# A change to a kernel

A Trainium2 kernel in raw Bass. Each change is traced through the code before it is run; then its result is given, and at the end why.

## The inputs

From the reference program:

~~~python
kernel_name = 'mk_macaron_d1_jaxref_r4_f77b80'
~~~

The reference program's inputs, by name, type and shape:

~~~text
L0_attn_x: float32 [2, 4096, 256]
L0_attn_Wq: float32 [256, 256]
L0_attn_bq: float32 [256]
L0_attn_Wk: float32 [256, 256]
L0_attn_bk: float32 [256]
L0_attn_Wv: float32 [256, 256]
L0_attn_bv: float32 [256]
L0_attn_Wo: float32 [256, 256]
L0_attn_bo: float32 [256]
L0_ffn_mix_kernel: float32 [3, 256]
L0_ffn_W1: float32 [9, 256, 64]
L0_ffn_b1: float32 [9, 64]
L0_ffn_W2: float32 [9, 64, 256]
L0_ffn_b2: float32 [9, 256]
L0_ffn_Wo1: float32 [256, 64]
L0_ffn_bo1: float32 [64]
L0_ffn_Wo2: float32 [64, 9]
L0_ffn_bo2: float32 [9]
L0_ffn_gamma: float32 [256]
L0_ffn_beta: float32 [256]
~~~

## The kernel

This version passes the check below. Parts that the changes do not touch are left out, as marked.

~~~python
import concourse.bass as bass
from concourse import mybir
from contextlib import ExitStack
F32 = mybir.dt.float32
F16 = mybir.dt.float16
BF16 = mybir.dt.bfloat16
ALU = mybir.AluOpType
ACT = mybir.ActivationFunctionType
AX = mybir.AxisListType
P = 128
B, S, D = 2, 4096, 256
NP, DM = 9, 64
DC = D // P
TT = 512
SUB = TT // P
NTT = B * S // TT
NT = S // TT
HC = (DM + NP * DM) // P
EPS = 1e-5
XS = 64.0
WS = 64.0
# ... lines 22 to 29 left out
STATS, ROWS, MIX, ROUTE, HIDDEN = 6, 5, 3, 2, 1
FIRST = ROUTE + 1
GROUPS = ((0, 2), (2, 2), (4, 1))
GROUP_OF = (0, 0, 1, 1, 2)
LAST = HC - 1
XBUF = 3
MASK_LOADS = 3
def macaron(nc, x, Wq, bq, Wk, bk, Wv, bv, Wo, bo, mix, W1, b1, W2, b2, Wo1, bo1, Wo2, bo2,
# ... lines 38 to 45 left out
    with ctx:
        def sb(name, shape, dt=F32):
            return ctx.enter_context(nc.sbuf_tensor(name, shape, dt))
        def sem(name):
            return ctx.enter_context(nc.semaphore(name))
        def cols(a, at, n):
            return a[:, bass.ds(at, n)]
# ... lines 53 to 84 left out
        square = f2.take(SUB * D, BF16)
        hm = f2.take((HC + 1) * TT)
        hhi = f2.take(2 * HC * TT, F16)
        hlo = f2.take(2 * HC * TT, F16)
# ... lines 89 to 111 left out
        w2_hi = sb("w2_hi", [P, HC, D], F16)
        w2_lo = sb("w2_lo", [P, HC, D], F16)
        w2_last = sb("w2_last", [P, D])
# ... lines 115 to 119 left out
        b1c = sb("b1c", [P, HC])
        bo1c = sb("bo1c", [DM, 1])
        kmix = sb("kmix", [P, DC, 3])
        gamma_b = sb("gamma_b", [P, D])
# ... lines 124 to 129 left out
        half = sb("half", [P, SUB])
# ... lines 131 to 137 left out
        w2_mean = sb("w2_mean", [P, HC])
        y_sq = sb("y_sq", [P, SUB])
        y_var = sb("y_var", [P, SUB])
        y_rstd = sb("y_rstd", [P, SUB])
        st = sb("st", [P, SETS, SUB, 6])
        x2_st = sb("x2_st", [P, NTT * SUB * 6])
# ... lines 144 to 150 left out
        PS = ctx.enter_context(nc.psum_tensor("PS", [P, 8, TT], F32))
        H_BANKS = 3
        ps_h, ps_o, ps_n = PS[:, 0:H_BANKS, :], PS[:, 4:6, :], PS[:, 6:8, :]
        ps_route = PS[:, 3, 0:SUB * 16].rearrange("p (u e) -> p u e", u=SUB)[:, :, 0:NP]
        ps_oh = PS[:, 3, TT // 2:].bitcast(F16)
        ps_s, ps_u, ps_x = PS[:, 0:4, :], PS[:, 4:6, :], PS[:, 6:8, :]
        waited = sem("waited")
        weights_in, w2_in, w2_cleared = sem("weights_in"), sem("w2_in"), sem("w2_cleared")
        attention_weights_in = sem("attention_weights_in")
        pool_const, fold_step, folded, woT_psum = sem("pool_const"), sem("fold_step"), sem("folded"), sem("woT_psum")
        fold_sums_done, wqk_hi_done, fold_done = sem("fold_sums_done"), sem("wqk_hi_done"), sem("fold_done")
        woT_done, wqk_psum, wvo_psum = sem("woT_done"), sem("wqk_psum"), sem("wvo_psum")
        x_in = [sem(f"x_in{i}") for i in range(NT)]
        kmix_ready, w1_step, w2_step = sem("kmix_ready"), sem("w1_step"), sem("w2_step")
        w1_ready, w2_ready = sem("w1_ready"), sem("w2_ready")
        n_stat, n_var, n_eps, n_rstd, n_neg, n_shift, n_done = (
            sem("n_" + s) for s in ("stat", "var", "eps", "rstd", "neg", "shift", "done"))
        a_stat, a_var, a_eps, a_rstd, a_neg, a_part, a_shift, a_done = (
            sem("a_" + s) for s in ("stat", "var", "eps", "rstd", "neg", "part", "shift", "done"))
        nT_psum, nT_done, edges_set = sem("nT_psum"), sem("nT_done"), sem("edges_set")
        xa_done, mix_part, mix_done = sem("xa_done"), sem("mix_part"), sem("mix_done")
        xhi_done, xlo_done = sem("xhi_done"), sem("xlo_done")
        h0_psum, h_psum, hb_done, tanh_done = sem("h0_psum"), sem("h_psum"), sem("hb_done"), sem("tanh_done")
        route_psum, route_step, oh_done = sem("route_psum"), sem("route_step"), sem("oh_done")
        ohT_psum, ohT_done, oh_stored, mask_in = sem("ohT_psum"), sem("ohT_done"), sem("oh_stored"), [sem("mask_in0"), sem("mask_in1")]
        hm_done, hhi_done, hlo_done = sem("hm_done"), sem("hhi_done"), sem("hlo_done")
# ... lines 177 to 182 stand in the diff
        maxT_psum, maxrow_psum = sem("maxT_psum"), sem("maxrow_psum")
        sub_done, exp_done, phi_done, plo_done = sem("sub_done"), sem("exp_done"), sem("phi_done"), sem("plo_done")
        u_hi_done, wvo_step = sem("u_hi_done"), sem("wvo_step")
        pv_done, u_done, out_psum, rden_done = sem("pv_done"), sem("u_done"), sem("out_psum"), sem("rden_done")
        a_in = sem("a_in")
        f_in = [sem(f"f_in{i}") for i in range(EARLY)]
        f_stat, f_var, f_eps, f_rstd, f_neg, f_shift, f_scaled = (
            sem("f_" + s) for s in ("stat", "var", "eps", "rstd", "neg", "shift", "scaled"))
        a_rows = [sem(f"a_rows{i}") for i in range(EARLY)]
        xr_in, x2_done, x2_stored = sem("xr_in"), sem("x2_done"), sem("x2_stored")
        x2_sums, x1_sums = sem("x2_sums"), sem("x1_sums")
# ... lines 194 to 232 left out
        def dram_tile(a, i):
            return a[bass.ds(i, 1)].rearrange("a p u d -> p (a u) d")
        def last_step(j):
            return is_int(j, NT - 1)
        def ahead_key_bank(t):
            return 2 if t % 2 == 0 else 0
        AHEAD_KEYS = 3
        LATE_BANK = 4
        last_banks = PS[:, 4:6, :]
        AHEAD_ROWS = 2
        def over_steps(eng, step):
            for j in range(3):
                step(j)
            with eng.Fori(3, NT - 3) as j:
                step(j)
            for j in range(NT - 3, NT):
                step(j)
        def over_pairs(eng, j, pair):
            if isinstance(j, int) and j < 2:
                return
# ... lines 253 to 256 left out
            elif not is_int(j, 2):
                with eng.Fori(1, j - 1) as m:
                    pair(m)
        def use(ph, t):
            return ph * NTT + t
        def on(t):
            return 0 <= t < NTT
        def rows_on(ph, t):
            return on(t) and not (ph == 1 and t < AHEAD_ROWS)
        def mix_on(ph, t):
            return on(t) and not (ph == 1 and t == 0)
        def x_rows(t):
            return cols(X, t % NT * SUB * D, SUB * D)
        def n_rows(t):
            return cols(N, t % NT * SUB * D, SUB * D)
        def loads(ph, t):
            return (ph * (NTT // NT) + t // NT + 1) - (1 if ph == 1 and t % NT < EARLY else 0)
# ... lines 274 to 276 left out
            return FIRST_SET + t if early(ph, t) else t % 2
        def counted(ph, t):
            return ph * (NTT - EARLY) + t
        def first_of(ph, t):
            k = t - (NTT - EARLY)
            return [k] if ph == 0 and 0 <= k < EARLY else []
        def out_banks(t):
# ... lines 284 to 289 stand in the diff
        assert FIRST_SET + EARLY == SETS
        FOLD = NTT - ROWS
        h_order = []
        for ph in range(2):
            for t in turns():
                h_order += [(use(ph, t + HIDDEN), c) for c in range(1, HC)] if on(t + HIDDEN) else []
                h_order += [(use(ph, t + FIRST), 0)] if on(t + FIRST) else []
        h_bank = {x: i % H_BANKS for i, x in enumerate(h_order)}
        h_before = {x: h_order[i - H_BANKS] if i >= H_BANKS else None for i, x in enumerate(h_order)}
        def chunk(a, t, c, n=1):
            return cols(a, (t % 2 * HC + c) * TT, n * TT)
        def whole(ph, c):
            return c == LAST
        def groups_before(ph, t):
            return use(ph, t) * (len(GROUPS) - 1)
        def masked_chunk(t, c, n=1):
            return cols(hm, (c + (t % 2 if c == LAST else 0)) * TT, n * TT)
        @block.sync
        def _(sp):
            def load(dst, src, landed, columns=False):
                sp.dma_start(dst, src, allow_slow_non_contiguous=columns).then_inc(landed, 16)
            def load_weights():
# ... lines 312 to 319 left out
                load(b1_s[:, 1:HC], b1_f[DM:].rearrange("(c p) -> p c", p=P), weights_in, columns=True)
# ... lines 321 to 324 left out
                w2_v = w2_s.rearrange("p (c d) -> p c d", c=HC)
                sp.wait_ge(w2_cleared, 1)
# ... lines 327 to 329 left out
                load(gamma_b[:, :], gamma.partition_broadcast(P), w2_in)
                load(beta_b[:, :], beta.partition_broadcast(P), w2_in)
            def load_attention_weights():
                landed = attention_weights_in
                sp.wait_ge(w1_ready, 1)
# ... lines 335 to 341 left out
            def ffn(ph, src, dst):
                def load_rows(t):
                    sp.dma_start(rows4(x_rows(t)), dram_tile(src, t)).then_inc(x_in[t % NT], 16)
                def spread(t):
                    g = use(ph, t)
                    there, m = oh_d[t % 2], chunk(mask, t, 0, HC).rearrange("p (c s) -> p c s", c=HC)
                    sp.wait_ge(ohT_done, g + 1)
                    if g >= 2:
                        sp.wait_ge(mask_in[g % 2], 16 * MASK_LOADS * (g // 2))
                    sp.dma_start(there, oh_t[:, :]).then_inc(oh_stored, 16)
                    if g >= 2:
                        sp.wait_ge(hm_done, HC * (g - 1))
                    sp.wait_ge(edges_set, 2 * ph + 1)
                    sp.wait_ge(oh_stored, 16 * (g + 1))
                    sp.dma_start(m[DM:P, :, :], there[0::2, :].unsqueeze(0).to_broadcast([DM, HC, TT]))\
                        .then_inc(mask_in[g % 2], 16)
                    sp.dma_start(m[0:DM, 1:, :], there[1::2, :].unsqueeze(0).to_broadcast([DM, HC - 1, TT]))\
                        .then_inc(mask_in[g % 2], 16)
                    sp.dma_start(m[0:NP, 0, :], there).then_inc(mask_in[g % 2], 16)
                def store(t):
                    g = use(ph, t)
                    sp.wait_ge(x1_done, g + 1)
# ... lines 364 to 369 stand in the diff
                        load_weights()
                for t in turns():
                    if on(t + ROUTE):
# ... lines 373 to 379 stand in the diff
                        if on(t - 1 + NT):
                            load_rows(t - 1 + NT)
                        elif ph == 0 and t - 1 + NT - NTT < EARLY:
                            load_first(x1_t, 0, [t - 1 + NT - NTT])
            def load_first(src, i, tiles):
                for t in tiles:
                    sp.dma_start(rows4(rows_in[t]), dram_tile(src, i + t)).then_inc(f_in[t], 16)
            def attention(b):
                def load_keys(t):
                    sp.dma_start(rows4(rows_in[t]), dram_tile(x1_t, b * NT + t)).then_inc(a_in, 16)
                def load_residual(j, rows=xr):
                    s = b * NT + j
                    if rows is xr:
                        sp.wait_ge(x2_stored, 16 * (s - 1 if is_int(j, NT - 1) else s) + 1)
                    sp.dma_start(rows4(rows), dram_tile(x1_t, s)).then_inc(xr_in, 16)
                def store(j, rows=xr):
                    s = b * NT + j
                    sp.wait_ge(x2_sums, SUB * s + SUB)
                    sp.dma_start(dram_tile(x2_t, s), rows4(rows)).then_inc(x2_stored, 16)
                sp.wait_ge(stored, 16 * NTT)
                sp.wait_ge(x2_stored, 16 * (b * NT) + 1)
# ... lines 401 to 404 left out
                for t in range(EARLY + 1, NT):
                    sp.wait_ge(aT_lo, DC * (b * NT + t) + DC)
                    sp.wait_ge(a_lo, b * NT + t)
# ... lines 408 to 410 left out
                with sp.Fori(NT - EARLY, NT - 3) as j:
                    store(j)
                    load_residual(j + 1)
                sp.wait_ge(aT_lo, DC * (b * NT + NT) + DC)
                sp.wait_ge(a_lo, b * NT + NT)
                sp.wait_ge(xr_in, 16 * (b * NT + NT - 2))
                load_residual(NT - 2, xr_beside)
                first = (x1_t, (b + 1) * NT) if b + 1 < B else (x2_t, 0)
                sp.wait_ge(pv_done, blocks(sp, b, NT - 1, 0) + SUB)
                load_first(*first, range(EARLY - 1))
                store(NT - 3)
                sp.wait_ge(xr_in, 16 * (b * NT + NT - 1))
                load_residual(NT - 1)
                sp.wait_ge(pv_done, blocks(sp, b, NT - 1, 1) + SUB)
                load_first(*first, range(EARLY - 1, EARLY))
                store(NT - 2, xr_beside)
                if b == B - 1:
                    sp.wait_ge(pv_done, blocks(sp, b, NT - 1, 2) + SUB)
                    for t in range(EARLY, NT):
                        sp.dma_start(rows4(x_rows(t)), dram_tile(x2_t, t)).then_inc(x_in[t % NT], 16)
                store(NT - 1)
            sp.sem_inc(x2_stored, 1)
            ffn(0, x_t, x1_t)
# ... lines 434 to 440 stand in the diff
            g.memset(th[DM:DM + 1, :], 1.0).then_inc(pool_const, 1)
            pool.wait_ge(pool_const, 1)
            g.memset(ident[:, :], 0.0).then_inc(pool_const, 1)
            g.memset(tri[:, :], 0.0).then_inc(pool_const, 1)
            g.memset(half[:, :], -0.5).then_inc(pool_const, 1)
            for e in range(NP):
                g.memset(prio[:, :, e:e + 1], float(NP - e)).then_inc(pool_const, 1)
# ... lines 448 to 452 left out
            def inverse_root(var_ready, eps_done, rstd_done, i, value, scale=1.0):
                wait_apart(pool, var_ready, value)
                g.tensor_scalar(veps[:, i, :], mv[:, i, :, 1], scale ** -2, EPS * scale ** -2, ALU.mult, ALU.add)\
                    .then_inc(eps_done, 1)
                pool.wait_ge(eps_done, value)
                g.tensor_tensor(rstd[:, i, :], veps[:, i, :], half[:, :], ALU.pow).then_inc(rstd_done, 1)
            def norm_scale(value, i, sems, scale=1.0):
                var_ready, eps_done, rstd_done, neg_done, shift_done = sems
                inverse_root(var_ready, eps_done, rstd_done, i, value, scale)
                g.tensor_scalar(neg[:, i, :], mv[:, i, :, 0], -1.0, None, ALU.mult).then_inc(neg_done, 1)
                wait_apart(pool, neg_done, value)
                pool.wait_ge(rstd_done, value)
                g.tensor_tensor(shift[:, i, :], neg[:, i, :], rstd[:, i, :], ALU.mult).then_inc(shift_done, 1)
            def ffn(ph):
                def result_scale(t):
                    k = use(ph, t)
                    pool.wait_ge(sq_done, k + 1)
                    g.tensor_scalar(y_var[:, :], y_sq[:, :], 1.0 / D, EPS, ALU.mult, ALU.add).then_inc(r_eps, 1)
                    pool.wait_ge(r_eps, k + 1)
                    if k >= 1:
                        pool.wait_ge(scaled_done, k)
                    g.tensor_tensor(y_rstd[:, :], y_var[:, :], half[:, :], ALU.pow).then_inc(r_rstd, 1)
                def residual(t):
                    k = use(ph, t)
                    if ph == 0 and t == 0:
                        pool.wait_ge(w2_ready, 1)
                    pool.wait_ge(n_done, k + 1)
                    if t < NTT - 1:
# ... lines 481 to 490 stand in the diff
                        if k >= 2:
                            pool.wait_ge(n_done, k - 1)
                        norm_scale(counted(ph, t + STATS) + 1, rows_set(ph, t + STATS),
                                   (n_var, n_eps, n_rstd, n_neg, n_shift))
                    elif first_of(ph, t):
                        first_scales(0, first_of(ph, t))
                for t in turns():
                    turn(t)
            def attention(b):
                def key_scale(t, i):
# ... lines 501 to 503 left out
                    norm_scale(value, i, (a_var, a_eps, a_rstd, a_neg, a_part), scale=XS)
                    wait_apart(pool, a_part, value)
                    g.tensor_scalar(shift[:, i, :], shift[:, i, :], XS * BETA, None, ALU.add).then_inc(a_shift, 1)
# ... lines 507 to 510 left out
                if b == 0:
                    pool.wait_ge(x1_done, NTT)
# ... lines 513 to 519 left out
            def first_scales(n, tiles):
                for t in tiles:
                    value, i = n * EARLY + t + 1, FIRST_SET + t
                    norm_scale(value, i, (f_var, f_eps, f_rstd, f_neg, f_shift))
                    g.tensor_scalar(key_rstd[:, t, :], rstd[:, i, :], XS, None, ALU.mult)
                    wait_apart(pool, f_shift, value)
                    g.tensor_scalar(key_shift[:, t, :], shift[:, i, :], XS, XS * BETA, ALU.mult, ALU.add)\
# ... lines 527 to 532 left out
        def _(dve):
            v = nc.vector
            v.memset(w2_s[:, 0:D], 0.0).then_inc(w2_cleared, 1)
            def prepare_first():
                w1h, w1l = (w[:, :, :].rearrange("p a b -> p (a b)") for w in (w1_hi, w1_lo))
                dve.wait_ge(weights_in, 16 * W1_LOADS)
                v.tensor_scalar(kmix[:, :, :], kmix[:, :, :], XS, None, ALU.mult).then_inc(kmix_ready, 1)
                v.tensor_scalar(w1h, w1_s, WS, None, ALU.mult).then_inc(w1_step, 1)
                v.tensor_scalar(b1c[:, 1:HC], b1_s[:, 1:HC], XS * WS, None, ALU.mult)
                v.tensor_scalar(b1c[DM:P, 0:1], b1_s[DM:P, 0:1], XS * WS, None, ALU.mult)
# ... lines 543 to 545 left out
                v.scalar_tensor_tensor(out=w1l, in0=w1_s, scalar=WS, in1=w1h, op0=ALU.mult, op1=ALU.subtract)\
                    .then_inc(w1_ready, 1)
                dve.wait_ge(kmix_ready, 1)
            def prepare_second():
                w2h, w2l = (w[:, :, :].rearrange("p a b -> p (a b)") for w in (w2_hi, w2_lo))
                dve.wait_ge(w2_in, 16 * W2_LOADS)
                v.tensor_reduce(w2_mean[:, :], w2_s.rearrange("p (c d) -> p c d", c=HC), AX.X, ALU.add)\
                    .then_inc(w2_step, 1)
                v.tensor_scalar(gamma_b[:, :], gamma_b[:, :], 0.5, None, ALU.mult)
                v.tensor_scalar(beta_b[:, :], beta_b[:, :], 0.5, None, ALU.mult)
                dve.wait_ge(w2_step, 1)
                v.tensor_scalar(w2_mean[:, :], w2_mean[:, :], -1.0 / D, None, ALU.mult).then_inc(w2_step, 1)
# ... lines 558 to 563 left out
                v.tensor_scalar(w2h, w2_s, WS, None, ALU.mult).then_inc(w2_step, 1)
# ... lines 565 to 567 left out
            def fold_offsets():
# ... lines 569 to 575 left out
                v.scalar_tensor_tensor(out=off_s[:, 0:3 * DC], in0=off_s[:, 0:3 * DC], scalar=-1.0 / D,
                                       in1=bqkv_s[:, 0:3 * DC], op0=ALU.mult, op1=ALU.add).then_inc(fold_step, 1)
            def fold_products():
# ... lines 579 to 589 left out
                v.tensor_scalar(wvo_hi[:, :, 0:D], wvo_f, WS, None, ALU.mult).then_inc(wvo_step, 1)
# ... lines 591 to 625 left out
            def mixed_before(ph, t, c):
                dve.wait_ge(xa_done, DC * use(ph, t) + c + 1)
                v.scalar_tensor_tensor(out=cols(xm, c * TT, TT), in0=cols(nT, c * NTC + t % NT * TT, TT),
                                       scalar=kmix[:, c, 0:1], in1=cols(xm, c * TT, TT), op0=ALU.mult, op1=ALU.add)\
                    .then_inc(mix_part, 1)
            def mixed_behind(ph, t, c):
                if t % NT < NT - 1:
                    dve.wait_ge(nT_done, use(ph, t) + 2)
                dve.wait_ge(mix_part, DC * use(ph, t) + c + 1)
                v.scalar_tensor_tensor(out=cols(xm, c * TT, TT), in0=cols(nT, c * NTC + t % NT * TT + 2, TT),
                                       scalar=kmix[:, c, 2:3], in1=cols(xm, c * TT, TT), op0=ALU.mult, op1=ALU.add)\
                    .then_inc(mix_done, 1)
            def mixed_low(ph, t):
                at = use(ph, t) % XBUF * DC * TT
                dve.wait_ge(xhi_done, use(ph, t) + 1)
                v.tensor_tensor(cols(xlo, at, DC * TT), xm, cols(xhi, at, DC * TT), ALU.subtract)\
                    .then_inc(xlo_done, 1)
            nT_edges = nT.rearrange("p (c s) -> p c s", c=DC)
            def set_beginnings():
                v.memset(nT_edges[:, :, 0:1], 0.0)
                v.memset(hb[0:DM, :], XS * WS)
                v.memset(chunk(mask, 0, 0)[0:DM, :], 0.0)
                v.memset(chunk(mask, 1, 0)[0:DM, :], 0.0).then_inc(edges_set, 1)
            def result_scaled(ph, t):
                dve.wait_ge(r_rstd, use(ph, t) + 1)
                for u in range(SUB):
                    at = cols(n_rows(t), u * D, D)
                    ins = v.scalar_tensor_tensor(out=at, in0=at, scalar=y_rstd[:, u:u + 1], in1=gamma_b[:, :],
                                                 op0=ALU.mult, op1=ALU.mult)
                ins.then_inc(scaled_done, 1)
            def result_added(ph, t):
                dve.wait_ge(xb_done, use(ph, t) + 1)
                dve.wait_ge(scaled_done, use(ph, t) + 1)
                v.tensor_tensor(n_rows(t), n_rows(t), x_rows(t), ALU.add).then_inc(x1_done, 1)
            def ffn(ph):
# ... lines 661 to 664 left out
                def input_sum(t, u):
# ... lines 666 to 670 left out
                    ins = v.bn_stats(st[:, rows_set(ph, t), u, :], cols(x_rows(t), u * D, D))
                    if u == SUB - 1:
                        ins.then_inc(n_stat, 1)
                def input_moments(t):
# ... lines 675 to 678 left out
                    dve.wait_ge(x2_sums, SUB * NTT)
                    dve.wait_ge(n_shift, n - 1)
                    for u in range(SUB):
                        ins = v.bn_aggr(mv[:, rows_set(ph, t), u, :], sums_at(t, u))
                    ins.then_inc(n_var, 1)
                def result(t):
                    dve.wait_ge(o_psum, use(ph, t) + 1)
# ... lines 686 to 691 stand in the diff
                        ins = v.bn_stats(sums_at(t, u), cols(n_rows(t), u * D, D))
                    ins.then_inc(x1_sums, 1)
                def route(t, step):
                    k = 4 * use(ph, t)
                    if step == 0:
                        dve.wait_ge(route_psum, use(ph, t) + 1)
                        v.tensor_reduce(r_max[:, :], ps_route, AX.X, ALU.max).then_inc(route_step, 1)
# ... lines 699 to 702 left out
                    if step == 2:
                        dve.wait_ge(route_step, k + 2)
                        v.tensor_tensor(r_pr[:, :, :], r_eq[:, :, :], prio[:, :, :], ALU.mult).then_inc(route_step, 1)
# ... lines 706 to 712 left out
                def masked(t, c):
                    g = use(ph, t)
                    at = masked_chunk(t, c)
                    if c in (0, 2) and t >= 1:
                        dve.wait_ge(hlo_done, groups_before(ph, t - 1) + GROUP_OF[c] + 1)
                    if c == LAST and g >= 2:
                        dve.wait_ge(o_psum, g - 1)
                    if c == 0:
                        dve.wait_ge(mask_in[g % 2], 16 * MASK_LOADS * (g // 2 + 1))
                        dve.wait_ge(hb_done, g + 1)
                        v.tensor_tensor(at, cols(hb, t % 2 * TT, TT), chunk(mask, t, 0), ALU.mult).then_inc(hm_done, 1)
                    else:
                        dve.wait_ge(h_psum, (HC - 1) * g + c)
                        v.scalar_tensor_tensor(out=at, in0=ps_h[:, h_bank[g, c], :], scalar=b1c[:, c:c + 1],
                                               in1=chunk(mask, t, c), op0=ALU.add, op1=ALU.mult).then_inc(hm_done, 1)
                def masked_low(t, i):
                    c, n = GROUPS[i]
                    dve.wait_ge(hhi_done, groups_before(ph, t) + i + 1)
                    v.tensor_tensor(chunk(hlo, t, c, n), masked_chunk(t, c, n), chunk(hhi, t, c, n), ALU.subtract)\
                        .then_inc(hlo_done, 1)
                def turn(t):
                    here, choice, mix, last = on(t + HIDDEN), on(t + ROUTE), mix_on(ph, t + MIX), on(t - 1)
                    rows = on(t + STATS) and not early(ph, t + STATS)
                    if ph == 0 and t == -MIX:
                        prepare_first()
                    if last:
                        result(t - 1)
# ... lines 740 to 776 left out
                    elif first_of(ph, t):
                        first_stats(first_of(ph, t))
                    if last and not left_over(ph, t - 1):
                        result_scaled(ph, t - 1)
                    if here:
                        masked_low(t + HIDDEN, 1)
                        if not whole(ph, LAST):
                            masked_low(t + HIDDEN, 2)
                    if last and not left_over(ph, t - 1):
                        result_added(ph, t - 1)
                        if ph == 0 and 0 <= t - 1 - NT < EARLY:
                            added_sums(t - 1)
                    if ph == 0 and t == -ROUTE:
# ... lines 790 to 797 stand in the diff
                    n = b * (NT - EARLY) + t - EARLY
                    dve.wait_ge(a_in, 16 * n + 16)
                    if not isinstance(t, int) or t > EARLY:
                        dve.wait_ge(a_shift, n)
                    row_sums(rows_in[NT - 1], 0, i, a_stat)
                    row_moments(i, a_stat, a_var, n + 1)
                def key_row(t, u, b=b):
# ... lines 805 to 808 left out
                    ins = v.tensor_scalar(cols(rows, u * D, D), cols(rows, u * D, D), key_rstd[:, t, u:u + 1],
                                          key_shift[:, t, u:u + 1], ALU.mult, ALU.add)
# ... lines 811 to 815 left out
                def keyT_low(t, c, bank, b=b):
                    dve.wait_ge(aT_hi, DC * (b * NT + t) + c + 1)
                    v.tensor_tensor(cols(KT_lo, c * S + t * TT, TT), PS[:, bank + c, :],
# ... lines 819 to 822 left out
                def q_low(j, c, b=b):
                    dve.wait_ge(q_hi_done, DC * (b * NT + j) + c + 1)
                    at = (j & 1) * (DC * TT) + c * TT
                    v.scalar_tensor_tensor(out=cols(q_lo, at, TT), in0=ps_x[:, c, :], scalar=QS / (XS * WS),
                                           in1=cols(q_hi, at, TT), op0=ALU.mult, op1=ALU.subtract)\
                        .then_inc(spare_free[c], 1)
                def score_max(j, m, i, diagonal, before, ring_m):
                    n = before + i
                    lo = i * P if diagonal else 0
                    at = ring_m + i * TT + lo
                    dve.wait_ge(abs_done, n + SUB + 1)
                    if diagonal:
                        v.tensor_tensor(cols(ring, at, P), cols(ring, at, P), tri[:, :], ALU.add)\
                            .then_inc(tri_done, 1)
                        dve.wait_ge(tri_done, SUB * (b * NT + j) + i + 1)
                    if isinstance(m, int) and m == 0 and i == 0:
                        v.tensor_copy(run_max[:, :], cols(ring, at, TT)).then_inc(max_done, 1)
                    else:
                        dve.wait_ge(max_done, n)
                        v.tensor_tensor(run_max[:, lo:], run_max[:, lo:], cols(ring, at, TT - lo), ALU.max)\
                            .then_inc(max_done, 1)
                def shifted(i, diagonal, ring_n):
                    lo = i * P if diagonal else 0
                    at = ring_n + i * TT + lo
                    v.tensor_tensor(cols(ring, at, TT - lo), cols(ring, at, TT - lo), max_row[:, lo:], ALU.subtract)\
# ... lines 848 to 853 left out
                def weighted_low(j):
                    dve.wait_ge(u_hi_done, b * NT + j + 1)
                    v.scalar_tensor_tensor(out=U_lo, in0=ps_u.rearrange("p c s -> p (c s)"), scalar=US, in1=U_hi,
                                           op0=ALU.mult, op1=ALU.subtract).then_inc(u_done, 1)
                def output(s, u, rows=xr):
                    banks = last_banks if is_int(s, NTT - 1) else ps_x
# ... lines 860 to 864 left out
                    v.scalar_tensor_tensor(out=cols(rows, u * D, D), in0=banks[:, u % 2, 0:D],
                                           scalar=rden[:, u:u + 1], in1=cols(rows, u * D, D),
                                           op0=ALU.mult, op1=ALU.add).then_inc(x2_done, 1)
# ... lines 868 to 1019 left out
                if b == B - 1:
                    weighted_low(NT - 1)
                    for u in range(SUB):
                        output(NTT - 1, u)
                        if u >= 1:
                            output_sums(NTT - 1, u - 1, xr)
                    output_sums(NTT - 1, SUB - 1, xr)
# ... lines 1027 to 1031 left out
        def _(act):
# ... lines 1033 to 1035 left out
            def normalised(ph, t):
                g, i = use(ph, t), rows_set(ph, t)
# ... lines 1038 to 1044 left out
                if t >= NT:
                    act.wait_ge(stored, 16 * (g - NT + 1))
                elif ph == 1 and t == EARLY:
                    act.wait_ge(x2_stored, 16 * NTT + 1)
                for u in range(SUB):
                    ins = a.activation(cols(n_rows(t), u * D, D), cols(x_rows(t), u * D, D), ACT.Identity,
                                       bias=shift[:, i, u:u + 1], scale=rstd[:, i, u:u + 1])
                ins.then_inc(n_done, 1)
            def transposed(ph, t):
                act.wait_ge(nT_psum, use(ph, t) + 1)
                a.activation(nT_v[:, :, bass.ds(t % NT * TT + 1, TT)], ps_n, ACT.Copy).then_inc(nT_done, 1)
            def middle(ph, t):
                g = use(ph, t)
                act.wait_ge(nT_done, g + 1)
# ... lines 1059 to 1063 left out
            def x_high(ph, t):
                g = use(ph, t)
                act.wait_ge(mix_done, DC * g + DC)
                if g >= XBUF:
                    act.wait_ge(h_psum, (HC - 1) * (g - XBUF + 1))
                a.activation(cols(xhi, g % XBUF * DC * TT, DC * TT), xm, ACT.Copy).then_inc(xhi_done, 1)
            def squares(ph, t):
                g = use(ph, t)
                act.wait_ge(y_done, g + 1)
                if g >= 1:
                    act.wait_ge(r_eps, g)
# ... lines 1075 to 1080 stand in the diff
                for u in range(SUB):
                    at = cols(rows_in[t], u * D, D)
                    ins = a.activation(at, at, ACT.Identity, bias=key_shift[:, t, u:u + 1], scale=key_rstd[:, t, u:u + 1])
                ins.then_inc(a_rows[t], 1)
            def ffn(ph):
                def scores(t):
                    g = use(ph, t)
# ... lines 1088 to 1091 left out
                    a.activation(th[0:DM, :], h[0:DM, :], ACT.Tanh, bias=bo1c[:, :], scale=1.0 / (XS * WS))\
                        .then_inc(tanh_done, 1)
                    if g >= 2:
                        act.wait_ge(hm_done, HC * (g - 2) + 1)
                    a.activation(cols(hb, t % 2 * TT, TT)[DM:P, :], h[DM:P, :], ACT.Identity, bias=b1c[DM:P, 0:1])\
                        .then_inc(hb_done, 1)
                def one_hot(t):
                    g = use(ph, t)
# ... lines 1100 to 1102 left out
                    a.activation(oh_t[:, :], ps_oh[0:NP, 0:TT], ACT.Copy, scale=1.0 / WS).then_inc(ohT_done, 1)
                def masked_high(t, i):
                    g = use(ph, t)
                    c, n = GROUPS[i]
                    if g >= 2 and i == 0:
                        act.wait_ge(o_psum, g - 1)
                    act.wait_ge(hm_done, HC * g + c + n)
                    a.activation(chunk(hhi, t, c, n), masked_chunk(t, c, n), ACT.Copy).then_inc(hhi_done, 1)
                def fold_sums():
                    act.wait_ge(attention_weights_in, 16 * ATTENTION_LOADS)
                    for i in range(3 * DC):
                        ins = a.activation(cols(wqkv_s, i * D, D), cols(wqkv_s, i * D, D), ACT.Copy,
                                           accum_out=off_s[:, i:i + 1])
# ... lines 1116 to 1122 left out
                def fold_woT():
                    act.wait_ge(woT_psum, 1)
                    a.activation(wo_t, PS[:, 6, :], ACT.Copy).then_inc(woT_done, 1)
                def fold_wqk_high():
                    act.wait_ge(wqk_psum, 1)
                    a.activation(wqk_hi[:, :, :].rearrange("p c d -> p (c d)"), PS[:, 7, :], ACT.Copy, scale=WS)\
# ... lines 1129 to 1137 left out
                def turn(t):
                    here, choice, mix, last = on(t + HIDDEN), on(t + ROUTE), mix_on(ph, t + MIX), on(t - 1)
                    if ph == 0 and t == -MIX:
                        act.wait_ge(kmix_ready, 1)
                    if ph == 0 and t == -ROUTE:
                        act.wait_ge(w1_ready, 1)
                    if choice:
                        scores(t + ROUTE)
                    if mix:
                        middle(ph, t + MIX)
# ... lines 1148 to 1154 stand in the diff
                    if choice:
                        one_hot(t + ROUTE)
                    if mix:
                        x_high(ph, t + MIX)
                    if here:
                        masked_high(t + HIDDEN, 0)
                        masked_high(t + HIDDEN, 1)
                        if not whole(ph, LAST):
# ... lines 1163 to 1167 left out
                for t in turns():
                    turn(t)
            def attention(b):
# ... lines 1171 to 1196 left out
                def keyT_high(t, c, bank, b=b):
                    act.wait_ge(aT_psum, DC * (b * NT + t) + c + 1)
                    a.activation(cols(KT_hi, c * S + t * TT, TT), PS[:, bank + c, :], ACT.Copy)\
# ... lines 1200 to 1206 left out
                def q_high(j, c, b=b):
                    act.wait_ge(q_psum, DC * (b * NT + j) + c + 1)
                    a.activation(cols(q_hi, (j & 1) * (DC * TT) + c * TT, TT), ps_x[:, c, :], ACT.Copy,
                                 scale=QS / (XS * WS)).then_inc(q_hi_done, 1)
                def absolute(i, diagonal, before, ring_m):
                    lo = i * P if diagonal else 0
                    act.wait_ge(s_psum, before + i + 1)
                    a.activation(cols(ring, ring_m + i * TT + lo, TT - lo), ps_s[:, i, lo:], ACT.Abs,
                                 scale=1.0 / (QS * XS * D ** 0.5)).then_inc(abs_done, 1)
# ... lines 1216 to 1314 left out
                if b == 0:
# ... lines 1316 to 1318 left out
                    act.wait_ge(stored, 16 * (NTT - 2))
# ... lines 1320 to 1353 left out
        def _(pe):
            t_ = nc.tensor
            def split_product(dst, pairs, start, stop, skip=False):
                last = 3 * len(pairs) - 1
                n = 0
                for (w_h, w_l), (x_h, x_l) in pairs:
                    for w, xx in ((w_h, x_h), (w_h, x_l), (w_l, x_h)):
                        ins = t_.matmul(dst, w, xx, start=start and n == 0, stop=stop and n == last,
                                        skip_group_check=skip)
                        n += 1
                return ins
# ... lines 1365 to 1368 left out
            def fold_transposes():
                pe.wait_ge(attention_weights_in, 16 * ATTENTION_LOADS)
                pe.wait_ge(nT_done, NTT)
# ... lines 1372 to 1376 left out
            def fold_products():
# ... lines 1378 to 1385 left out
                for d in range(DC):
                    for c in range(DC):
                        ins = t_.matmul(PS[:, 6, d * D:(d + 1) * D], wv_f[:, c * D + d * P:c * D + (d + 1) * P],
# ... lines 1389 to 1392 left out
            def transposed(ph, t):
                g = use(ph, t)
                pe.wait_ge(n_done, g + 1)
                if g >= 1:
                    pe.wait_ge(nT_done, g)
                for c in range(DC):
                    ins = transpose_rows(ps_n[:, c, :], n_rows(t), c)
                ins.then_inc(nT_psum, 1)
            def hidden(ph, t, c):
                g = use(ph, t)
# ... lines 1403 to 1407 left out
                elif before:
                    pe.wait_ge(hm_done, HC * before[0] + before[1] + 1)
                x_at = g % XBUF * DC * TT
                split_product(ps_h[:, h_bank[g, c], :],
# ... lines 1412 to 1414 left out
            def ffn(ph):
                def route(t):
                    pe.wait_ge(tanh_done, use(ph, t) + 1)
                    for u in range(SUB):
                        ins = t_.matmul(ps_route[:, u, :], th[:, u * P:(u + 1) * P], wo2[:, :], start=True, stop=True)
                    ins.then_inc(route_psum, 1)
                def choice(t):
                    pe.wait_ge(oh_done, use(ph, t) + 1)
                    if use(ph, t) >= 1:
                        pe.wait_ge(ohT_done, use(ph, t))
                    for u in range(SUB):
                        ins = t_.transpose(ps_oh[0:NP, u * P:(u + 1) * P], oh[:, u, :], ident16[:, :])
                    ins.then_inc(ohT_psum, 1)
                def path(t, c):
                    g = use(ph, t)
                    if c == 0 and t == NTT - 1:
                        pe.wait_ge(nT_done, g + 1)
                        pe.wait_ge(fold_done, 1)
                    elif c == 0 and g >= 1:
                        pe.wait_ge(y_done, g)
                        if ph == 1 and t == 0:
                            pe.wait_ge(x2_done, SUB * NTT)
                    if whole(ph, c):
                        pe.wait_ge(hm_done, HC * g + c + 1)
                    else:
                        pe.wait_ge(hlo_done, groups_before(ph, t) + GROUP_OF[c] + 1)
                    rows, high, low = masked_chunk(t, c), chunk(hhi, t, c), chunk(hlo, t, c)
                    for u in range(SUB):
                        dst = out_banks(t)[:, u // 2, (u % 2) * D:(u % 2 + 1) * D]
                        if whole(ph, c):
                            ins = t_.matmul(dst, cols(rows, u * P, P), w2_last[:, :], start=False, stop=True,
                                            skip_group_check=True)
                        else:
                            ins = split_product(dst, [((cols(high, u * P, P), cols(low, u * P, P)),
                                                       (w2_hi[:, c, :], w2_lo[:, c, :]))],
# ... lines 1450 to 1456 stand in the diff
                    if choose:
                        route(t + ROUTE)
                    if second:
                        hidden(ph, t + HIDDEN, 1)
                    if here:
                        path(t, 0)
                    if second:
# ... lines 1464 to 1488 left out
                for t in turns():
                    turn(t)
            def attention(b):
                def keys(t, c, bank, b=b):
                    rows_wait(pe, b, t)
                    transpose_rows(PS[:, bank + c, :], rows_in[t if isinstance(t, int) else NT - 1], c)\
# ... lines 1495 to 1497 left out
                def query(j, k, c):
                    pe.wait_ge(spare_free[c], k + 1)
                    split_product(ps_x[:, c, :],
# ... lines 1501 to 1503 left out
                def scores(before, m, i, q, diagonal):
                    lo = i * P if diagonal else 0
                    pe.wait_ge(abs_done, before + i + 1)
                    at = m * TT + i * P
                    split_product(ps_s[:, i, lo:],
                                  [((cols(KT_hi, d * S + at, P), cols(KT_lo, d * S + at, P)),
                                    (cols(q_hi, q + lo + d * TT, TT - lo), cols(q_lo, q + lo + d * TT, TT - lo)))
                                   for d in range(DC)], True, True).then_inc(s_psum, 1)
                def values(before, m, i, diagonal):
                    lo = i * P if diagonal else 0
                    pe.wait_ge(plo_done, before + i + 3)
                    at = (m * SUB + i) * D
                    for c in range(DC):
                        ins = split_product(ps_u[:, c, lo:],
                                            [((cols(KV_hi, at + c * P, P), cols(KV_lo, at + c * P, P)),
                                              (p_hi[:, i * TT + lo:(i + 1) * TT], p_lo[:, i * TT + lo:(i + 1) * TT]))],
                                            is_int(m, 0) and i == 0, i == SUB - 1, skip=True)
# ... lines 1521 to 1649 left out
                if b == 0:
                    pe.wait_ge(y_done, NTT - 1)
# ... lines 1652 to 1654 left out
                    pe.wait_ge(y_done, NTT)
# ... lines 1656 to 1714 left out
~~~

## The check

Each version is built for the chip and then run in the instruction-level simulator with its race detector on. The run must end, and the outputs must be finite and agree with the reference within bounds. A version can fail by a data race, a semaphore race, a deadlock, NaN or inf, wrong values, a read of memory that it has not written, or a refusal by the build. The simulator fills memory that was never written with NaN and refuses most reads of bytes that still belong to an earlier tile.

## Change 1, to the kernel above

~~~diff
--- before.py
+++ after.py
@@ -177,6 +177,9 @@
         o_psum, y_done, sq_done, r_eps, r_rstd = (sem("o_psum"), sem("y_done"), sem("sq_done"), sem("r_eps"),
                                                   sem("r_rstd"))
         scaled_done, xb_done, x1_done, stored = sem("scaled_done"), sem("xb_done"), sem("x1_done"), sem("stored")
+        last_psum, last_y, last_sq, last_eps = sem("last_psum"), sem("last_y"), sem("last_sq"), sem("last_eps")
+        last_rstd, last_scaled, last_added = sem("last_rstd"), sem("last_scaled"), sem("last_added")
+        last_stored = [sem(f"last_stored{u}") for u in range(SUB)]
         a_hi, a_lo, aT_psum, aT_hi, aT_lo = sem("a_hi"), sem("a_lo"), sem("aT_psum"), sem("aT_hi"), sem("aT_lo")
         q_psum, q_hi_done, spare_free = sem("q_psum"), sem("q_hi_done"), [sem("spare_free0"), sem("spare_free1")]
         s_psum, abs_done, tri_done, max_done = sem("s_psum"), sem("abs_done"), sem("tri_done"), sem("max_done")
@@ -284,6 +287,8 @@
             return ps_n if t == NTT - 1 else ps_o
         def left_over(ph, t):
             return ph == 0 and t >= NTT - 2
+        def by_rows(ph, t):
+            return ph == 1 and t == NTT - 1
         def turns():
             return range(-STATS, NTT + 1)
         FIRST_SET = 2
@@ -364,6 +369,11 @@
                     if g >= 1:
                         sp.wait_ge(stored, 16 * g)
                     sp.dma_start(dram_tile(dst, t), rows4(n_rows(t))).then_inc(stored, 16)
+                def store_by_rows(t):
+                    for u in range(SUB):
+                        sp.wait_ge(last_added, u + 1)
+                        sp.dma_start(dram_tile(dst, t)[:, u, :],
+                                     cols(n_rows(t), u * D, D)).then_inc(last_stored[u], 16)
                 for t in range(NT) if ph == 0 else ():
                     load_rows(t)
                     if t == 2:
@@ -373,7 +383,9 @@
                         spread(t + ROUTE)
                     if ph == 0 and t == 1:
                         load_attention_weights()
-                    if on(t - 1):
+                    if on(t - 1) and by_rows(ph, t - 1):
+                        store_by_rows(t - 1)
+                    elif on(t - 1):
                         store(t - 1)
                         if ph == 1 and t == 1:
                             sp.wait_ge(x2_stored, 16 * NTT + 1)
@@ -434,7 +446,9 @@
             for b in range(B):
                 attention(b)
             ffn(1, x2_t, out_t)
-            sp.wait_ge(stored, 16 * 2 * NTT)
+            sp.wait_ge(stored, 16 * (2 * NTT - 1))
+            for u in range(SUB):
+                sp.wait_ge(last_stored[u], 16)
         @block.gpsimd
         def _(pool):
             g = nc.gpsimd
@@ -481,10 +495,23 @@
                         pool.wait_ge(hm_done, HC * (k + 1) + 1)
                     g.tensor_tensor(rows4(x_rows(t)), rows4(x_rows(t)),
                                     beta_b[:, :].unsqueeze(1).to_broadcast([P, SUB, D]), ALU.add).then_inc(xb_done, 1)
+                def row_scales():
+                    pool.wait_ge(scaled_done, 2 * NTT - 1)
+                    for u in range(SUB):
+                        pool.wait_ge(last_sq, u + 1)
+                        g.tensor_scalar(y_var[:, u:u + 1], y_sq[:, u:u + 1], 1.0 / D, EPS, ALU.mult, ALU.add)\
+                            .then_inc(last_eps, 1)
+                        pool.wait_ge(last_eps, u + 1)
+                        g.tensor_tensor(y_rstd[:, u:u + 1], y_var[:, u:u + 1], half[:, u:u + 1], ALU.pow)\
+                            .then_inc(last_rstd, 1)
                 def turn(t):
-                    if on(t - 1):
+                    if t == NTT - 1:
+                        residual(t)
+                    if on(t - 1) and by_rows(ph, t - 1):
+                        row_scales()
+                    elif on(t - 1):
                         result_scale(t - 1)
-                    if on(t):
+                    if on(t) and t < NTT - 1:
                         residual(t)
                     if on(t + STATS) and not early(ph, t + STATS):
                         k = use(ph, t + STATS)
@@ -686,6 +713,29 @@
                     v.scalar_tensor_tensor(out=n_rows(t), in0=out_banks(t).rearrange("p a b -> p (a b)"),
                                            scalar=1.0 / (XS * WS), in1=n_rows(t), op0=ALU.mult, op1=ALU.add)\
                         .then_inc(y_done, 1)
+                def row_result(t, u):
+                    dve.wait_ge(last_psum, u + 1)
+                    at = cols(n_rows(t), u * D, D)
+                    v.scalar_tensor_tensor(out=at, in0=out_banks(t)[:, u // 2, (u % 2) * D:(u % 2 + 1) * D],
+                                           scalar=1.0 / (XS * WS), in1=at, op0=ALU.mult, op1=ALU.add)\
+                        .then_inc(last_y, 1)
+                def row_added(t, u):
+                    at = cols(n_rows(t), u * D, D)
+                    dve.wait_ge(last_rstd, u + 1)
+                    v.scalar_tensor_tensor(out=at, in0=at, scalar=y_rstd[:, u:u + 1], in1=gamma_b[:, :],
+                                           op0=ALU.mult, op1=ALU.mult).then_inc(last_scaled, 1)
+                    dve.wait_ge(last_scaled, u + 1)
+                    v.tensor_tensor(at, at, cols(x_rows(t), u * D, D), ALU.add).then_inc(last_added, 1)
+                def last_turns(t):
+                    result(t - 1)
+                    for u in range(SUB - 1):
+                        row_result(t, u)
+                    result_scaled(ph, t - 1)
+                    result_added(ph, t - 1)
+                    row_result(t, SUB - 1)
+                    dve.wait_ge(xb_done, use(ph, t) + 1)
+                    for u in range(SUB):
+                        row_added(t, u)
                 def added_sums(t):
                     dve.wait_ge(x1_done, t + 1)
                     for u in range(SUB):
@@ -790,8 +840,10 @@
                         prepare_second()
                     if ph == 0 and t == FOLD:
                         fold_offsets()
-                for t in turns():
+                for t in turns() if ph == 0 else turns()[:-2]:
                     turn(t)
+                if ph == 1:
+                    last_turns(NTT - 1)
             def attention(b):
                 s_last = b * NT - 1
                 def key_stats(t, i):
@@ -1075,6 +1127,12 @@
                 for u in range(SUB):
                     ins = a.activation(cols(square, u * D, D), cols(n_rows(t), u * D, D), ACT.Square, accum_out=y_sq[:, u:u + 1])
                 ins.then_inc(sq_done, 1)
+            def row_squares(t):
+                act.wait_ge(r_eps, use(1, t))
+                for u in range(SUB):
+                    act.wait_ge(last_y, u + 1)
+                    a.activation(cols(square, u * D, D), cols(n_rows(t), u * D, D), ACT.Square,
+                                 accum_out=y_sq[:, u:u + 1]).then_inc(last_sq, 1)
             def first_key_rows(t):
                 act.wait_ge(f_scaled, t + 1)
                 act.wait_ge(f_in[t], 16)
@@ -1148,7 +1206,9 @@
                     if ph == 0 and t == NTT - 1:
                         first_key_rows(0)
                         first_key_rows(1)
-                    if last and not (ph == 0 and t == NTT):
+                    if last and by_rows(ph, t - 1):
+                        row_squares(t - 1)
+                    elif last and not (ph == 0 and t == NTT):
                         squares(ph, t - 1)
                     if rows_on(ph, t + ROWS):
                         normalised(ph, t + ROWS)
@@ -1450,7 +1510,23 @@
                                                 c == 0 and u % 2 == 0, c == LAST, skip=True)
                     if c == HC - 1:
                         ins.then_inc(o_psum, 1)
+                def path_by_rows(t):
+                    g = use(ph, t)
+                    pe.wait_ge(nT_done, g + 1)
+                    pe.wait_ge(hlo_done, groups_before(ph, t) + len(GROUPS) - 1)
+                    pe.wait_ge(hm_done, HC * g + HC)
+                    for u in range(SUB):
+                        dst = out_banks(t)[:, u // 2, (u % 2) * D:(u % 2 + 1) * D]
+                        for c in range(LAST):
+                            split_product(dst, [((cols(chunk(hhi, t, c), u * P, P), cols(chunk(hlo, t, c), u * P, P)),
+                                                 (w2_hi[:, c, :], w2_lo[:, c, :]))],
+                                          c == 0 and u % 2 == 0, False, skip=True)
+                        t_.matmul(dst, cols(masked_chunk(t, LAST), u * P, P), w2_last[:, :], start=False, stop=True,
+                                  skip_group_check=True).then_inc(last_psum, 1)
                 def turn(t):
+                    if by_rows(ph, t):
+                        path_by_rows(t)
+                        return
                     here, second, choose = on(t), on(t + HIDDEN), on(t + ROUTE)
                     if ph == 0 and t == 0:
                         pe.wait_ge(w2_ready, 1)
~~~

### Trace

1. Hunks in order.
 - Semaphores: `last_psum`, `last_y`, `last_sq`, `last_eps`, `last_rstd`, `last_scaled`, `last_added` and four `last_stored[u]`.
 - `by_rows(ph, t)`: true only for ph 1, t = 15 (NTT = 16), so g = 31.
 - Sync: `store_by_rows` sends four [128, 256] rows out of `n_rows(15)`. The final waits become `stored` ≥ 16·31 plus 16 on each `last_stored[u]`.
 - Pool: `row_scales` works on columns of `y_var`, `y_rstd`, `y_sq`. `residual(15)` moves ahead of `result_scale(14)`, in both phases.
 - Vector: `row_result`, `row_added`, `last_turns`. Phase 1 drops turns 15 and 16.
 - Scalar: `row_squares` writes columns of `square` and `y_sq`.
 - Tensor: `path_by_rows` writes `out_banks(15)` = `ps_n` = PS banks 6 and 7, row by row. Turn 15 of phase 1 returns afterwards.

2. Counts of the old semaphores. `o_psum` now ends at 31. The last `result` is `result(14)`, which waits for `use(1,14)+1` = 31. Other printed waits are `g - 1` ≤ 30. `y_done`, `sq_done`, `r_eps`, `r_rstd`, `scaled_done` and `x1_done` also end at 31. `pool.wait_ge(scaled_done, 2 * NTT - 1)` asks for 31 and `act.wait_ge(r_eps, use(1, t))` asks for 31. Tile 30's store feeds `stored` to 16·31. All are reachable.

3. Dropped vector turns. `turns()` is -6..16, and `[:-2]` removes 15 and 16. At t = 15, `here` is on(16), `choice` is on(17) and `mix` needs on(18), all false. Tile 15's masks and `masked_low` belong to turn 14 because HIDDEN = 1. The printed work left in turn 15 is result, scale and add of tile 14, all present in `last_turns`. No printed producer is lost.

4. Can the engines block each other? Tensor waits for `nT_done` ≥ 32, `hlo_done` ≥ 31·2+2 = 64 and `hm_done` ≥ 160, all produced in earlier turns. Vector runs `result(14)` (y_done 31), then `row_result` 0..2 on `last_psum` 1..3, then `result_scaled(14)` on `r_rstd` 31. Scalar's `squares(14)` needs only y_done 31 and `r_eps` 30. Pool's turn 15 runs `residual(15)`, which needs `n_done` 32, given by Scalar at turn 10; then `result_scale(14)`. Pool's turn 16 waits for `scaled_done` 31, which Vector gives before `row_result(15, 3)`. Rows then pass last_y, last_sq, last_eps, last_rstd, last_scaled, last_added. No cycle.

5. Does the moved `residual(15)` touch rows still being read? It writes `x_rows(15)`, slot 7. `n_done` ≥ k+1 covers Scalar's read of that slot. The visible `hm_done` wait sits under `if t < NTT - 1`, so it never applied to tile 15. `xb_done` still rises in tile order, 14 before 15. Phase 0 gets the same order with no new dependency on tile 14. Closed.

6. SBUF statistics. Would Scalar overwrite `y_sq` while Pool reads tile 14's? `r_eps` 31 completes that read before row 0. Would Pool overwrite `y_rstd` while Vector scales tile 14? `scaled_done` 31 closes it. Each row uses its own column, and `last_sq`, `last_eps` and `last_rstd` at u+1 order the writer before the reader. Each semaphore has one incrementing engine.

7. `n_rows(15)`. Row u is normalised by Scalar and transposed by Tensor; `nT_done` 32 lies before `path_by_rows`, so `last_psum` carries that order to Vector. `row_result` writes it, `last_y` precedes the square, and `last_rstd` ≥ u+1 implies the square is finished before `row_added` overwrites the row. The second vector instruction waits for `last_scaled`. The store waits for `last_added` u+1. Closed.

8. Accumulation bits in banks 6 and 7. For u = 0, `c == 0 and u % 2 == 0` gives start on the first product only and clears bank 6. Columns 0:256 receive 4 chunks × 3 products plus the `w2_last` matmul. For u = 1, start is False; columns 256:512 have clear bits, so the first write overwrites and the rest add. Rows 2 and 3 do the same in bank 7. Running rows outside chunks leaves the sums correct. `nT_done` 32 also completes Scalar's earlier read of `ps_n`.

9. Who reads bank 6 while row 1 is being written? Tensor finishes u = 0 with `.then_inc(last_psum, 1)` and continues at once with u = 1 into `out_banks(t)[:, 0, 256:512]`, bank 6, all 128 partitions. There is no wait inside the u loop. Vector runs `dve.wait_ge(last_psum, u + 1)` with u = 0, value 1, and then reads `out_banks(t)[:, 0, 0:256]`, also bank 6. The bytes differ, but bank and all four quadrants are the same. The Trainium skill's page "PSUM — Partial Sum Buffer" states that a TensorE write and a VectorE read on one bank and quadrant at once raise PSUM_COLLISION, disjoint columns included, and that the chip does not arbitrate.

10. Does another wait separate them? Row 1 takes 13 matmuls of 256 columns, so the window is wide. Vector could be delayed by `result(14)`, which waits for `o_psum` 31, but tile 14's product precedes this path on Tensor, so that delay is bounded timing and not an order. Tensor waits for neither `last_y` nor anything else after row 0. The same pair recurs in bank 7: `row_result(15, 2)` at `last_psum` 3 against Tensor's writes for u = 3. The read of row 1 (bank 6) against u = 2 (bank 7) is harmless, and so is `result(14)` on banks 4 and 5.

11. Is bank sharing of this kind already ordered in the printed code? The old path increments `o_psum` only after every row of the last chunk, so Vector read after Tensor left both banks. Attention's `output` uses `banks[:, u % 2, 0:D]`, one bank for each neighbouring row. In bank 3, `choice` waits for `oh_done`, which follows the route work. The new row handover is a different pattern: half a bank read while its other half is written.

12. Remaining operands. The row stores are [128, 256] on both sides. Pool touches only SBUF (`y_sq`, `y_var`, `half`, `y_rstd`). `row_result` has one PSUM input. Eleven semaphores are added; the full total cannot be formed from the printed lines.

13. Weighing. Counts, SBUF order, accumulation bits and progress all hold, and the arithmetic would be right. The one fault is the unordered PSUM access of step 9, present in bank 6 first and again in bank 7. Forecast: the race detector reports a PSUM bank conflict between Tensor's row 1 matmuls and Vector's `row_result(15, 0)`. The doubt is whether the detector orders by bank or only by bytes.

Verdict before the run: it fails with a data race (chance of passing: 24 in 100).

### Result

The version failed with a data race.

~~~text
PsumBankConflict: PSUM bank conflict (core 0): DVE READ(PS) and the earlier PE WRITE(PS) both use PSUM bank 6, partitions 0-31, and nothing orders them: the earlier instruction is PE instruction #7410 and engine DVE is only synchronized with PE instructions through #7397.
Prior Instruction I-21482 :  PE Matmult out=[dt.float32@PS_set+3328:[[4096, 128], [1, 256]]] in=[dt.float32@w2_last_set:[[256, 128], [1, 256]], dt.float32@R2_set+10880:[[16384, 128], [1, 128]]] start_tensor_calc=False stop_tensor_calc=True tile_size=(128, 128) tile_position=(0, 0)  update:S[last_psum]++1
Current Instruction I-6945 : DVE TensorScalarPtr wait:S[last_psum]>=1 out=[dt.float32@R3_set+7168:[[8192, 128], [1, 256]]] in=[dt.float32@PS_set+3072:[[4096, 128], [1, 256]], 0.000244140625, dt.float32@R3_set+7168:[[8192, 128], [1, 256]]] op0=AluOpType.mult reverse0=False op1=AluOpType.add reverse1=False apply_transpose=False is_tensor_scalar_addr=False is_scalar_tensor_tensor=True is_tensor_tensor_scan=False negate_second_output=False  update:S[last_y]++1
~~~

## Trying a fix

Step 9 found this fault. PE #7410, the `w2_last` matmul of row 1, writes bank 6 at offset 3328, while DVE's `row_result(15, 0)` reads offset 3072 after `last_psum` 1, which covers PE only through #7397. Separate banks for the four rows preserve their overlap.

~~~diff
--- before.py
+++ after.py
@@ -717,5 +717,5 @@
                     dve.wait_ge(last_psum, u + 1)
                     at = cols(n_rows(t), u * D, D)
-                    v.scalar_tensor_tensor(out=at, in0=out_banks(t)[:, u // 2, (u % 2) * D:(u % 2 + 1) * D],
+                    v.scalar_tensor_tensor(out=at, in0=PS[:, (u + 6) % 8, 0:D],
                                            scalar=1.0 / (XS * WS), in1=at, op0=ALU.mult, op1=ALU.add)\
                         .then_inc(last_y, 1)
@@ -1517,9 +1517,9 @@
                     pe.wait_ge(hm_done, HC * g + HC)
                     for u in range(SUB):
-                        dst = out_banks(t)[:, u // 2, (u % 2) * D:(u % 2 + 1) * D]
+                        dst = PS[:, (u + 6) % 8, 0:D]
                         for c in range(LAST):
                             split_product(dst, [((cols(chunk(hhi, t, c), u * P, P), cols(chunk(hlo, t, c), u * P, P)),
                                                  (w2_hi[:, c, :], w2_lo[:, c, :]))],
-                                          c == 0 and u % 2 == 0, False, skip=True)
+                                          c == 0, False, skip=True)
                         t_.matmul(dst, cols(masked_chunk(t, LAST), u * P, P), w2_last[:, :], start=False, stop=True,
                                   skip_group_check=True).then_inc(last_psum, 1)
~~~

Rows now use banks 6, 7, 0 and 1, each starting its own group. `nT_done` 32 frees 6 and 7. `hm_done` 160 covers Vector's hidden reads in 0 and 1, and `hb_done` and `tanh_done` cover Scalar's. Tile 14 stays in banks 4 and 5. No wait or count changes. The remaining risk is a later fault in the row tail or a left-out user of banks 0 and 1. Chance of passing: 87 in 100.

The patched version passed the check.

The check passes, so the bank conflict is gone, and the simulator found no further fault in the row tail. The patch cures the fault: writer and reader use one bank for each row, rows 2 and 3 included, without an added wait, and Tensor can still run ahead of Vector. It gives up nothing of the change. Its two hunks were run only together, and the patched version was not run on a chip.

## Why change 1 failed

The rule comes from the PSUM page of the Trainium skill: two engines on one bank × quadrant must be ordered, even at disjoint columns. Before the change, `path` raised `o_psum` only once, after all four rows of the last chunk, so Vector read when Tensor had left both banks.

A chip would be harmed whenever the accesses overlap: the page gives PSUM_COLLISION, status 1004 and mostly wrong read data. Not run on a chip.

The trace in hindsight. Step 9 decided it, and step 10 rightly found no wait on `last_y` or anything else between rows. The result settles the doubt in step 13: between two engines in PSUM the detector goes by bank and quadrant, not only by bytes. Bank 7 for rows 2 and 3 follows from the code but no message names it; the patched version removes that one too. Step 12 left the semaphore total open, since it cannot be formed from the printed lines; the patched version keeps all eleven new semaphores and passes the build.

To carry over. When a completion signal moves from a whole PSUM tile to its rows, check whether a later row of the writer shares a bank and quadrant with a row just released, with nothing that orders its write after the read; disjoint columns do not separate the engines.
